# A change to a kernel

A Trainium2 kernel in raw Bass. Each change is traced through the code before it is run; then its result is given, and at the end why.

## The inputs

From the reference program:

~~~python
kernel_name = 'mk_dlrm_tower_d1_rec_r8_5defe3'
~~~

The reference program's inputs, by name, type and shape:

~~~text
r_bottom_output: float32 [512, 128]
ids: int32 [512, 26]
tbl_0: float32 [125000, 128]
tbl_1: float32 [12500, 128]
tbl_2: float32 [1000, 128]
tbl_3: float32 [12500, 128]
tbl_4: float32 [12500, 128]
tbl_5: float32 [1000, 128]
tbl_6: float32 [12500, 128]
tbl_7: float32 [12500, 128]
tbl_8: float32 [1250, 128]
tbl_9: float32 [1000, 128]
tbl_10: float32 [12500, 128]
tbl_11: float32 [1000, 128]
tbl_12: float32 [1250, 128]
tbl_13: float32 [1000, 128]
tbl_14: float32 [1250, 128]
tbl_15: float32 [12500, 128]
tbl_16: float32 [1250, 128]
tbl_17: float32 [12500, 128]
tbl_18: float32 [1000, 128]
tbl_19: float32 [1250, 128]
tbl_20: float32 [1000, 128]
tbl_21: float32 [1250, 128]
tbl_22: float32 [1000, 128]
tbl_23: float32 [1000, 128]
tbl_24: float32 [1250, 128]
tbl_25: float32 [1250, 128]
W_top1: float32 [479, 512]
b_top1: float32 [512]
W_top2: float32 [512, 256]
b_top2: float32 [256]
W_top3: float32 [256, 1]
~~~

## The kernel

This version passes the check below.

~~~python
from contextlib import ExitStack
import concourse.bass as bass
from concourse import mybir
FP32 = mybir.dt.float32
FP32R = mybir.dt.float32r
INT32 = mybir.dt.int32
ALU = mybir.AluOpType
ACT = mybir.ActivationFunctionType
def feature_slots(small, first_half, F):
    always = [f for f in range(1, F) if f not in small]
    return [0] + always + small[first_half:] + small[:first_half]
def triangle(F, CH):
    rows = [F - 1 - CH * m for m in range(F // CH)]
    return rows, [sum(rows[:m]) for m in range(len(rows))]
def dlrm_program(nc, bottom_t, ids, ids_t, tables, small, first_half, w1_pairs, w1_bottom, b1, W2, b2, W3, y_out):
    P = 128
    D, B = bottom_t.shape
    TABLES = len(tables)
    F = TABLES + 1
    TILES = B // P
    FS = 32
    GS = P // FS
    GROUPS = P // GS
    H1, H2 = W2.shape
    N1, N2 = H1 // P, H2 // P
    NR = 8
    Q = tables[small[0] - 1].shape[0] // NR
    assert all(tables[f - 1].shape[0] == NR * Q for f in small)
    PLAIN = 2
    HB = B // 2
    TH = TILES // 2
    lookups = [(0, j) for j in range(first_half)]
    lookups += [(1, j) for j in (*range(PLAIN, len(small)), *range(PLAIN))]
    LK = len(lookups)
    half_done = [first_half - 1, LK - 1]
    def splits(q):
        return q >= PLAIN and lookups[q][1] not in [j for _, j in lookups[PLAIN:q]]
    def splits_by(q):
        return sum(splits(i) for i in range(q + 1))
    loads = [q for q in range(LK) if q < PLAIN or splits(q)]
    WB = 3
    def split_no(j):
        return next(splits_by(q) for q in range(PLAIN, LK) if lookups[q][1] == j)
    def by_act(q):
        return 1 + q % 2 if splits(q) else 2
    def chunks_a(q):
        return sum(by_act(i) for i in range(q))
    def chunks_v(q):
        return NR * q - chunks_a(q)
    RA, RV = 6, 14
    RI = 5
    slots = feature_slots(small, first_half, F)
    slot_of = {f: s for s, f in enumerate(slots)}
    TU = 4
    def gathered(t):
        return slots[1:F - (first_half if t < TH else len(small))]
    def xunits(t):
        g = gathered(t)
        return [g[i:i + TU] for i in range(0, len(g), TU)]
    place = {f: k for k, f in enumerate(gathered(0))}
    GB = 4
    GU = 2 * GB
    NG = GROUPS // GU
    last = TILES - 1
    FR = 3
    CH = 3
    rows, first_row = triangle(F, CH)
    KZ = sum(rows)
    PACKS = len(rows)
    WEIGHTS = 6
    def xposes(t, u0=0, u1=F):
        return [("xpose", t, u) for u in range(u0, min(u1, len(xunits(t))))]
    def grams(t):
        return [("gram", NG * t + v) for v in range(NG)]
    def smalls(q0, q1):
        return [("small", q) for q in range(q0, q1)]
    def woven(steps, others, start=0):
        out = []
        others = list(others)
        for n, x in enumerate(steps[:-1]):
            out.append(x)
            if n >= start and others:
                out.append(others.pop(0))
        return out + others + steps[-1:]
    def named(text):
        kinds = {"s": "small", "g": "gram", "a": "layer 1", "b": "layer 2", "c": "layer 3"}
        return [("xpose", int(w[1]), int(w[2])) if w[0] == "x" else (kinds[w[0]], int(w[1:])) for w in text.split()]
    plan = named("""s0 s1 s2 x00 s3 x01 s4 x02 s5 x03 s6 x04
g0 g1 x10 g2 g3 x11 s7 s8 x12 s9 s10 x13 a0 s11 x14 b0 g4 x20 c0 s12 g5 s13 g6 x21 g7 s14 x22 x23 x24
g8 g9 x30 g10 g11 a1 x31 b1 x32 c1 x33 x34 g12 g13 g14 g15 a2 b2 c2 a3 b3 c3""")
    xsteps = [x for x in plan if x[0] in ("small", "xpose")]
    def copier(x):
        return "dve" if x[0] == "xpose" and x[1] and x[2] % 2 else "act"
    def copies_by(engine, x):
        return sum(copier(y) == engine for y in xsteps[:xsteps.index(x) + 1])
    def fills(x):
        return sum(y[0] != "small" for y in xsteps[:xsteps.index(x) + 1])
    ctx = ExitStack()
    with ctx:
        def sb(name, shape, dt=FP32):
            return ctx.enter_context(nc.sbuf_tensor(name, shape, dt))
        def pb(name, shape):
            return ctx.enter_context(nc.psum_tensor(name, shape, FP32))
        def sem(name):
            return ctx.enter_context(nc.semaphore(name))
        idx = sb("idx", [P, TILES, TABLES], INT32)
        ident = sb("ident", [P, P])
        row_int = sb("row_int", [P, NR], INT32)
        row = sb("row", [P, NR])
        minus_row = sb("minus_row", [P, NR])
        feat = sb("feat", [P, 2, len(gathered(0)), D])
        whole = sb("whole", [Q, WB, NR, D])
        hi = sb("hi", [Q, len(small), NR, D], FP32R)
        lo = sb("lo", [Q, len(small), NR, D], FP32R)
        ids_all = sb("ids_all", [Q, RI, HB], INT32)
        distance = sb("distance", [Q, HB])
        onehot_a = sb("onehot_a", [Q, RA, HB], FP32R)
        onehot_v = sb("onehot_v", [Q, RV, HB], FP32R)
        featT = sb("featT", [D, FR * P, FS])
        bottomT = sb("bottomT", [D, B])
        z = sb("z", [F, F, P])
        zT = sb("zT", [P, 2, CH, P])
        w1z = sb("w1z", [KZ, CH, H1])
        w1b = sb("w1b", [D, H1])
        w2 = sb("w2", [P, N1, H2])
        w3 = sb("w3", [P, N2])
        b1c = sb("b1c", [P, N1])
        b2c = sb("b2c", [P, N2])
        h1 = sb("h1", [P, N1, P])
        h2 = sb("h2", [P, N2, P])
        y = sb("y", [1, B])
        psX = [pb(f"psX{i}", [P, TU, P]) for i in range(2)]
        psG = [pb(f"psG{i}", [P, 2, 512]) for i in range(2)]
        psL = [pb(f"psL{i}", [P, 4, P]) for i in range(2)]
        idx_in = sem("idx_in")
        bottom_in = sem("bottom_in")
        rows_in = [[sem(f"rows_in_{t}_{u}") for u in range(len(xunits(t)))] for t in range(TILES)]
        whole_in = [sem(f"whole_in_{i}") for i in range(WB)]
        ids_in = [sem(f"ids_in_{i}") for i in range(RI)]
        weights_in = sem("weights_in")
        ident_zeroed = sem("ident_zeroed")
        ident_made = sem("ident_made")
        row_numbered = sem("row_numbered")
        row_made = sem("row_made")
        pads_zeroed = sem("pads_zeroed")
        hi_made = sem("hi_made")
        lo_made = sem("lo_made")
        distance_made = sem("distance_made")
        onehot_a_made = sem("onehot_a_made")
        onehot_v_made = sem("onehot_v_made")
        onehot_a_used = sem("onehot_a_used")
        onehot_v_used = sem("onehot_v_used")
        xfilled = sem("xfilled")
        xcopied_a = sem("xcopied_a")
        xcopied_v = sem("xcopied_v")
        gram_done = sem("gram_done")
        zcopied_a = sem("zcopied_a")
        zcopied_v = sem("zcopied_v")
        packed = [sem(f"packed_{i}") for i in range(2)]
        packed_by_pool = sem("packed_by_pool")
        l1_done = sem("l1_done")
        h1_a = sem("h1_a")
        h1_v = sem("h1_v")
        l2_done = sem("l2_done")
        h2_a = sem("h2_a")
        h2_v = sem("h2_v")
        l3_done = sem("l3_done")
        y_made = sem("y_made")
        y_out_done = sem("y_out_done")
        xcopied = {"act": xcopied_a, "dve": xcopied_v}
        block = ctx.enter_context(nc.Block())
        def gram_block(n, s):
            v = psG[n % 2][FS * s:FS * s + F, :, 0:GB * GS * F]
            return v.rearrange("i k (g s j) -> i s j k g", g=GB, s=GS)[:, s]
        def z_block(n, s):
            b0 = GS * GU * (n % NG)
            v = z[:, :, b0:b0 + GS * GU].rearrange("i j (k g s) -> i s j k g", k=2, s=GS)
            return v[:, s]
        def tileT(t):
            b0 = P * ((t + 1) % FR)
            return featT[:, b0:b0 + P, :]
        def pack(eng, t, m, done):
            eng.dma_start(zT[first_row[m]:first_row[m] + rows[m], t % 2, :, :],
                          z[CH * m + 1:F, CH * m:CH * m + CH, :]).then_inc(done, 16)
        POOL_PACKS = 3
        @block.sync
        def _(sp):
            def load_ids(q):
                h, j = lookups[q]
                if q >= RI:
                    sp.wait_ge(onehot_a_made, chunks_a(q - RI + 1))
                    sp.wait_ge(onehot_v_made, chunks_v(q - RI + 1))
                sp.dma_start(ids_all[:, q % RI], ids_t[small[j] - 1:small[j], HB * h:HB * (h + 1)].to_broadcast([Q, HB])
                             ).then_inc(ids_in[q % RI], 16)
            def load_small(q):
                l = loads.index(q)
                if l >= WB:
                    before = loads[l - WB]
                    if before < PLAIN:
                        sp.wait_ge(onehot_a_used, chunks_a(before + 1))
                        sp.wait_ge(onehot_v_used, chunks_v(before + 1))
                    else:
                        sp.wait_ge(lo_made, splits_by(before))
                sp.dma_start(whole[:, l % WB], tables[small[lookups[q][1]] - 1].rearrange("(q r) d -> q r d", r=NR)
                             ).then_inc(whole_in[l % WB], 16)
            sp.dma_start(idx[:], ids.rearrange("(t p) f -> p t f", p=P)).then_inc(idx_in, 16)
            for j in range(2):
                load_ids(j)
                load_small(j)
            load_small(2)
            for q in range(2, RI):
                load_ids(q)
            sp.dma_start(bottomT[:], bottom_t).then_inc(bottom_in, 16)
            WEIGHT_LOADS = [
                (w1z[:], w1_pairs.rearrange("(c p) n -> p c n", c=CH)),
                (w1b[:], w1_bottom),
                (w2[:], W2.rearrange("(k p) n -> p k n", p=P)),
                (w3[:], W3.rearrange("(k p) o -> p (k o)", p=P)),
                (b1c[:], b1.rearrange("(k p) -> p k", p=P)),
                (b2c[:], b2.rearrange("(k p) -> p k", p=P)),
            ]
            WEIGHTS_AFTER = first_half - 3
            def pack_tile(t):
                sp.wait_ge(zcopied_a, 2 * NG * (t + 1))
                sp.wait_ge(zcopied_v, 2 * NG * (t + 1))
                if t >= 2:
                    sp.wait_ge(l1_done, N1 * (t - 1))
                for m in range(POOL_PACKS if t == last else 0, PACKS):
                    pack(sp, t, m, packed[t % 2])
            for kind, *at in plan:
                if kind == "small":
                    q = at[0]
                    if q + WB in loads:
                        load_small(q + WB)
                    if q + RI < LK:
                        load_ids(q + RI)
                    if q == WEIGHTS_AFTER:
                        with nc.allow_non_contiguous_dma(reason="a bias or a weight column over partitions"):
                            for dst, src in WEIGHT_LOADS:
                                sp.dma_start(dst, src).then_inc(weights_in, 16)
                elif kind == "gram" and at[0] % NG == NG - 1:
                    pack_tile(at[0] // NG)
            sp.wait_ge(y_made, TILES)
            sp.dma_start(y_out.rearrange("b o -> o b"), y[0:1, :]).then_inc(y_out_done, 16)
            sp.wait_ge(y_out_done, 16)
        @block.gpsimd
        def _(pool):
            nc.gpsimd.memset(ident[:], 0.0).then_inc(ident_zeroed, 1)
            nc.gpsimd.iota(row_int[:], pattern=[[1, NR]], base=0, channel_multiplier=NR).then_inc(row_numbered, 1)
            pool.wait_ge(ident_zeroed, 1)
            nc.gpsimd.affine_select(out=ident[:], in_=ident[:], compare_op=ALU.not_equal, fill=1.0, base=0,
                                    pattern=[[-1, P]], channel_multiplier=1).then_inc(ident_made, 1)
            pool.wait_ge(idx_in, 16)
            for t in range(TILES):
                for u, unit in enumerate(xunits(t)):
                    if t >= 2:
                        pool.wait_ge(xfilled, fills(("xpose", t - 2, u)))
                    for f in unit:
                        nc.gpsimd.indirect_dma_start(
                            feat[:, t % 2, place[f], :], None, tables[f - 1],
                            bass.IndirectOffsetOnAxis(idx[:, t, f - 1:f], 0)).then_inc(rows_in[t][u], 16)
            pool.wait_ge(zcopied_a, 2 * NG * TILES)
            pool.wait_ge(zcopied_v, 2 * NG * TILES)
            pool.wait_ge(l1_done, N1 * (last - 1))
            for m in range(POOL_PACKS):
                pack(pool, last, m, packed_by_pool)
        @block.tensor
        def _(pe):
            def x_free(n):
                if n >= 2:
                    before = xsteps[n - 2]
                    pe.wait_ge(xcopied[copier(before)], copies_by(copier(before), before))
            def look_up(n, q):
                x_free(n)
                h, j = lookups[q]
                out = psX[n % 2][:, 0:TH, :].rearrange("d t b -> d (t b)")
                if q < PLAIN:
                    pe.wait_ge(whole_in[q % WB], 16)
                else:
                    pe.wait_ge(hi_made, split_no(j))
                    pe.wait_ge(lo_made, split_no(j))
                ca = by_act(q)
                for r in range(NR):
                    if r < ca:
                        k = chunks_a(q) + r
                        onehot, made, used = onehot_a[:, k % RA, :], onehot_a_made, onehot_a_used
                    else:
                        k = chunks_v(q) + r - ca
                        onehot, made, used = onehot_v[:, k % RV, :], onehot_v_made, onehot_v_used
                    pe.wait_ge(made, k + 1)
                    if q < PLAIN:
                        done = nc.tensor.matmul(out, whole[:, q % WB, r, :], onehot.bitcast(FP32),
                                                start=(r == 0), stop=(r == NR - 1))
                    else:
                        nc.tensor.matmul(out, hi[:, j, r, :], onehot, start=(r == 0), stop=False)
                        done = nc.tensor.matmul(out, lo[:, j, r, :], onehot, start=False, stop=(r == NR - 1))
                    done.then_inc(used, 1)
            def transpose(n, t, u):
                x_free(n)
                pe.wait_ge(rows_in[t][u], 16 * len(xunits(t)[u]))
                for k, f in enumerate(xunits(t)[u]):
                    done = nc.tensor.transpose(psX[n % 2][:, k, :], feat[:, t % 2, place[f], :], ident[:])
                done.then_inc(xfilled, 1)
            def gram(n):
                t, v = n // NG, n % NG
                if v == 0:
                    newest = ("xpose", t, len(xunits(t)) - 1)
                    pe.wait_ge(xcopied_a, max(copies_by("act", newest),
                                              copies_by("act", ("small", half_done[t // TH]))))
                    if copies_by("dve", newest):
                        pe.wait_ge(xcopied_v, copies_by("dve", newest))
                if n == 0:
                    pe.wait_ge(pads_zeroed, 1)
                if n >= 2:
                    pe.wait_ge(zcopied_a, 2 * (n - 1))
                    pe.wait_ge(zcopied_v, 2 * (n - 1))
                for g in range(GU):
                    b = GS * (GU * v + g)
                    four = tileT(t)[:, b:b + GS, :]
                    done = nc.tensor.matmul(psG[n % 2][:, g // GB, (g % GB) * GS * F:(g % GB + 1) * GS * F],
                                            four.rearrange("d s f -> d (s f)"), four[:, :, 0:F],
                                            start=True, stop=True)
                done.then_inc(gram_done, 1)
            def layer_1(t):
                if t == 0:
                    pe.wait_ge(weights_in, 16 * WEIGHTS)
                if t >= 1:
                    pe.wait_ge(h2_v, t)
                    pe.wait_ge(y_made, t)
                mine = POOL_PACKS if t == last else 0
                pe.wait_ge(packed[t % 2], 16 * (PACKS * (t // 2 + 1) - mine))
                if mine:
                    pe.wait_ge(packed_by_pool, 16 * mine)
                h1_read = (h1_a, h1_v)
                for o in range(N1):
                    if o >= 2:
                        pe.wait_ge(h1_read[o % 2], 2 * t + o // 2)
                    out = psL[o % 2][:, o // 2, :]
                    for c in range(CH):
                        nc.tensor.matmul(out, w1z[:, c, P * o:P * (o + 1)], zT[0:KZ, t % 2, c, :],
                                         start=(c == 0), stop=False)
                    nc.tensor.matmul(out, w1b[:, P * o:P * (o + 1)], bottomT[:, P * t:P * (t + 1)],
                                     start=False, stop=True).then_inc(l1_done, 1)
            def layer_2(t):
                pe.wait_ge(h1_a, 2 * (t + 1))
                for o in range(N2):
                    for c in range(N1):
                        if (o, c) == (0, N1 - 1):
                            pe.wait_ge(h1_v, 2 * (t + 1))
                        elif (o, c) == (0, 1):
                            pe.wait_ge(h1_v, 2 * t + 1)
                        done = nc.tensor.matmul(psL[o][:, 2, :], w2[:, c, P * o:P * (o + 1)],
                                                h1[:, c, :], start=(c == 0), stop=(c == N1 - 1))
                    done.then_inc(l2_done, 1)
            def layer_3(t):
                for c, ready in enumerate((h2_a, h2_v)):
                    pe.wait_ge(ready, t + 1)
                    done = nc.tensor.matmul(psL[0][0:1, 3, :], w3[:, c:c + 1], h2[:, c, :],
                                            start=(c == 0), stop=(c == N2 - 1))
                done.then_inc(l3_done, 1)
            pe.wait_ge(ident_made, 1)
            for kind, *at in plan:
                if kind == "small":
                    look_up(xsteps.index((kind, *at)), *at)
                elif kind == "xpose":
                    transpose(xsteps.index((kind, *at)), *at)
                elif kind == "gram":
                    gram(*at)
                elif kind == "layer 1":
                    layer_1(*at)
                elif kind == "layer 2":
                    layer_2(*at)
                else:
                    layer_3(*at)
        def copy_rows(eng_copy, t, u):
            k, s0 = len(xunits(t)[u]), slot_of[xunits(t)[u][0]]
            n = xsteps.index(("xpose", t, u))
            return eng_copy(tileT(t)[:, :, s0:s0 + k],
                            psX[n % 2][:, 0:k, :].rearrange("d f b -> d b f"))
        @block.scalar
        def _(act):
            def split_high(q):
                l, j = loads.index(q), lookups[q][1]
                act.wait_ge(whole_in[l % WB], 16 * (l // WB + 1))
                nc.scalar.activation(hi[:, j], whole[:, l % WB], ACT.Copy).then_inc(hi_made, 1)
            def make_onehot(q):
                act.wait_ge(ids_in[q % RI], 16 * (q // RI + 1))
                for r in range(by_act(q)):
                    k = chunks_a(q) + r
                    if k:
                        act.wait_ge(onehot_a_made, k)
                    nc.scalar.activation(distance[:], ids_all[:, q % RI], ACT.Abs,
                                         bias=minus_row[0:Q, r:r + 1]).then_inc(distance_made, 1)
                    act.wait_ge(distance_made, k + 1)
                    if k >= RA:
                        act.wait_ge(onehot_a_used, k - RA + 1)
                    nc.scalar.activation(onehot_a[:, k % RA, :], distance[:], ACT.Relu, bias=1.0,
                                         scale=-1.0).then_inc(onehot_a_made, 1)
            def copy_looked_up(q):
                h, j = lookups[q]
                n = xsteps.index(("small", q))
                act.wait_ge(onehot_v_used, chunks_v(q + 1))
                t = TH * h
                if q == first_half:
                    act.wait_ge(gram_done, NG * (t + TH - FR))
                b0 = P * ((t + 1) % FR)
                nc.scalar.activation(featT[:, b0:b0 + HB, slot_of[small[j]]],
                                     psX[n % 2][:, 0:TH, :].rearrange("d t b -> d (t b)"),
                                     ACT.Copy).then_inc(xcopied_a, 1)
            def copy_transposed(t, u):
                n = xsteps.index(("xpose", t, u))
                act.wait_ge(xfilled, fills(("xpose", t, u)))
                if u == 0:
                    act.wait_ge(bottom_in, 16)
                    nc.scalar.activation(tileT(t)[:, :, slot_of[0]], bottomT[:, P * t:P * (t + 1)], ACT.Copy)
                copy_rows(lambda out, in_: nc.scalar.activation(out, in_, ACT.Copy), t, u).then_inc(xcopied_a, 1)
            def copy_gram(n):
                t = n // NG
                if t and n % NG == 0:
                    act.wait_ge(packed[(t - 1) % 2], 16 * PACKS * ((t + 1) // 2))
                act.wait_ge(gram_done, n + 1)
                for s in (0, 1):
                    nc.scalar.activation(z_block(n, s), gram_block(n, s), ACT.Copy).then_inc(zcopied_a, 1)
            def layer_1(t):
                if t == 0:
                    act.wait_ge(weights_in, 16 * WEIGHTS)
                for o in (0, 2):
                    act.wait_ge(l1_done, N1 * t + o + 1)
                    nc.scalar.activation(h1[:, o, :], psL[0][:, o // 2, :], ACT.Relu,
                                         bias=b1c[:, o:o + 1]).then_inc(h1_a, 1)
            def layer_2(t):
                act.wait_ge(l2_done, N2 * t + 1)
                nc.scalar.activation(h2[:, 0, :], psL[0][:, 2, :], ACT.Relu, bias=b2c[:, 0:1]).then_inc(h2_a, 1)
            def layer_3(t):
                act.wait_ge(l3_done, t + 1)
                nc.scalar.activation(y[0:1, P * t:P * (t + 1)], psL[0][0:1, 3, :], ACT.Copy).then_inc(y_made, 1)
            act.wait_ge(row_made, 2)
            make_onehot(0)
            make_onehot(1)
            for kind, *at in plan:
                if kind == "small":
                    q, = at
                    if q + 2 < LK and splits(q + 2):
                        split_high(q + 2)
                    if q + 2 < LK:
                        make_onehot(q + 2)
                    copy_looked_up(q)
                elif kind == "xpose":
                    if copier((kind, *at)) == "act":
                        copy_transposed(*at)
                elif kind == "gram":
                    copy_gram(*at)
                elif kind == "layer 1":
                    layer_1(*at)
                elif kind == "layer 2":
                    layer_2(*at)
                else:
                    layer_3(*at)
        @block.vector
        def _(dve):
            def split_low(q):
                j = lookups[q][1]
                dve.wait_ge(hi_made, splits_by(q))
                nc.vector.tensor_tensor(lo[:, j], whole[:, loads.index(q) % WB], hi[:, j], ALU.subtract
                                        ).then_inc(lo_made, 1)
            def prepare(q):
                if splits(q):
                    split_low(q)
                dve.wait_ge(ids_in[q % RI], 16 * (q // RI + 1))
                for r in range(by_act(q), NR):
                    k = chunks_v(q) + r - by_act(q)
                    if k >= RV:
                        dve.wait_ge(onehot_v_used, k - RV + 1)
                    nc.vector.tensor_scalar(onehot_v[:, k % RV, :], ids_all[:, q % RI], row[0:Q, r:r + 1],
                                            None, ALU.is_equal).then_inc(onehot_v_made, 1)
            def copy_transposed(t, u):
                dve.wait_ge(xfilled, fills(("xpose", t, u)))
                copy_rows(nc.vector.tensor_copy, t, u).then_inc(xcopied_v, 1)
            def copy_gram(n):
                t = n // NG
                if t and n % NG == 0:
                    dve.wait_ge(packed[(t - 1) % 2], 16 * PACKS * ((t + 1) // 2))
                dve.wait_ge(gram_done, n + 1)
                for s in (2, 3):
                    nc.vector.tensor_copy(z_block(n, s), gram_block(n, s)).then_inc(zcopied_v, 1)
            def layer_1(t):
                if t == 0:
                    dve.wait_ge(weights_in, 16 * WEIGHTS)
                for o in (1, 3):
                    dve.wait_ge(l1_done, N1 * t + o + 1)
                    nc.vector.tensor_scalar(h1[:, o, :], psL[1][:, o // 2, :], b1c[:, o:o + 1], 0.0,
                                            ALU.add, ALU.max).then_inc(h1_v, 1)
            def layer_2(t):
                dve.wait_ge(l2_done, N2 * t + 2)
                nc.vector.tensor_scalar(h2[:, 1, :], psL[1][:, 2, :], b2c[:, 1:2], 0.0,
                                        ALU.add, ALU.max).then_inc(h2_v, 1)
            dve.wait_ge(row_numbered, 1)
            nc.vector.tensor_copy(row[:], row_int[:]).then_inc(row_made, 1)
            dve.wait_ge(row_made, 1)
            nc.vector.tensor_scalar(minus_row[:], row[:], -1.0, None, ALU.mult).then_inc(row_made, 1)
            nc.vector.memset(featT[:, :, F:FS], 0.0).then_inc(pads_zeroed, 1)
            prepare(0)
            for kind, *at in plan:
                if kind == "small":
                    if at[0] + 1 < LK:
                        prepare(at[0] + 1)
                elif kind == "xpose":
                    if copier((kind, *at)) == "dve":
                        copy_transposed(*at)
                elif kind == "gram":
                    copy_gram(*at)
                elif kind == "layer 1":
                    layer_1(*at)
                elif kind == "layer 2":
                    layer_2(*at)
def kernel(**inputs):
    import numpy as _np
    import concourse.bacc as _bacc
    from concourse import mybir as _mybir
    from concourse.bass_utils import run_bass_kernel_spmd as _run
    nc = _bacc.Bacc("TRN2", target_bir_lowering=False, num_devices=1)
    F = 1 + inputs["ids"].shape[1]
    table_names = [f"tbl_{i}" for i in range(F - 1)]
    small = [f for f in range(1, F) if inputs[table_names[f - 1]].shape[0] == 1000][:8]
    first_half = 7
    W1 = _np.asarray(inputs["W_top1"])
    slots, CH = feature_slots(small, first_half, F), 3
    rows, first_row = triangle(F, CH)
    w1_pairs = _np.zeros((CH, sum(rows), W1.shape[1]), W1.dtype)
    for i in range(F):
        for j in range(i + 1, F):
            f, g = sorted((slots[i], slots[j]))
            pair = f * (F - 1) - f * (f - 1) // 2 + g - f - 1
            w1_pairs[i % CH, first_row[i // CH] + j - (CH * (i // CH) + 1)] = W1[pair]
    laid_out = {
        "bottom_t": _np.asarray(inputs["r_bottom_output"]).T,
        "ids": inputs["ids"],
        "ids_t": _np.asarray(inputs["ids"]).T,
        "w1_pairs": w1_pairs.reshape(-1, W1.shape[1]),
        "w1_bottom": W1[F * (F - 1) // 2:],
        "b1": inputs["b_top1"], "W2": inputs["W_top2"], "b2": inputs["b_top2"], "W3": inputs["W_top3"],
        **{name: inputs[name] for name in table_names},
    }
    arrays, args = {}, {}
    for name, value in laid_out.items():
        a = _np.ascontiguousarray(value)
        arrays[f"in_{name}"] = a
        args[name] = nc.dram_tensor(f"in_{name}", a.shape, _mybir.dt.from_np(a.dtype), kind="ExternalInput").ap()
    y = nc.dram_tensor("out_y", (inputs["ids"].shape[0], 1), _mybir.dt.float32, kind="ExternalOutput").ap()
    dlrm_program(nc, args["bottom_t"], args["ids"], args["ids_t"], [args[n] for n in table_names], small, first_half,
                 args["w1_pairs"], args["w1_bottom"], args["b1"], args["W2"], args["b2"], args["W3"], y)
    r = _run(nc, [arrays], core_ids=[0])
    return r.results[0]["out_y"]
~~~

## The check

Each version is built for the chip and then run in the instruction-level simulator with its race detector on. The run must end, and the outputs must be finite and agree with the reference within bounds. A version can fail by a data race, a semaphore race, a deadlock, NaN or inf, wrong values, a read of memory that it has not written, or a refusal by the build. The simulator fills memory that was never written with NaN and refuses most reads of bytes that still belong to an earlier tile.

## Change 1, to the kernel above

~~~diff
--- before.py
+++ after.py
@@ -26,7 +26,7 @@
     NR = 8
     Q = tables[small[0] - 1].shape[0] // NR
     assert all(tables[f - 1].shape[0] == NR * Q for f in small)
-    PLAIN = 2
+    PLAIN = 1
     HB = B // 2
     TH = TILES // 2
     lookups = [(0, j) for j in range(first_half)]
@@ -38,7 +38,7 @@
     def splits_by(q):
         return sum(splits(i) for i in range(q + 1))
     loads = [q for q in range(LK) if q < PLAIN or splits(q)]
-    WB = 3
+    WB = 4
     def split_no(j):
         return next(splits_by(q) for q in range(PLAIN, LK) if lookups[q][1] == j)
     def by_act(q):
@@ -47,8 +47,8 @@
         return sum(by_act(i) for i in range(q))
     def chunks_v(q):
         return NR * q - chunks_a(q)
-    RA, RV = 6, 14
-    RI = 5
+    RA, RV = 6, 12
+    RI = 4
     slots = feature_slots(small, first_half, F)
     slot_of = {f: s for s, f in enumerate(slots)}
     TU = 4
@@ -142,6 +142,7 @@
         ident_made = sem("ident_made")
         row_numbered = sem("row_numbered")
         row_made = sem("row_made")
+        minus_row_made = sem("minus_row_made")
         pads_zeroed = sem("pads_zeroed")
         hi_made = sem("hi_made")
         lo_made = sem("lo_made")
@@ -204,12 +205,9 @@
                 sp.dma_start(whole[:, l % WB], tables[small[lookups[q][1]] - 1].rearrange("(q r) d -> q r d", r=NR)
                              ).then_inc(whole_in[l % WB], 16)
             sp.dma_start(idx[:], ids.rearrange("(t p) f -> p t f", p=P)).then_inc(idx_in, 16)
-            for j in range(2):
-                load_ids(j)
-                load_small(j)
-            load_small(2)
-            for q in range(2, RI):
+            for q in range(WB):
                 load_ids(q)
+                load_small(q)
             sp.dma_start(bottomT[:], bottom_t).then_inc(bottom_in, 16)
             WEIGHT_LOADS = [
                 (w1z[:], w1_pairs.rearrange("(c p) n -> p c n", c=CH)),
@@ -434,9 +432,13 @@
             def layer_3(t):
                 act.wait_ge(l3_done, t + 1)
                 nc.scalar.activation(y[0:1, P * t:P * (t + 1)], psL[0][0:1, 3, :], ACT.Copy).then_inc(y_made, 1)
-            act.wait_ge(row_made, 2)
-            make_onehot(0)
-            make_onehot(1)
+            act.wait_ge(row_numbered, 1)
+            nc.scalar.activation(minus_row[:], row_int[:], ACT.Copy, scale=-1.0).then_inc(minus_row_made, 1)
+            act.wait_ge(minus_row_made, 1)
+            for q in range(2):
+                if splits(q):
+                    split_high(q)
+                make_onehot(q)
             for kind, *at in plan:
                 if kind == "small":
                     q, = at
@@ -497,7 +499,6 @@
             dve.wait_ge(row_numbered, 1)
             nc.vector.tensor_copy(row[:], row_int[:]).then_inc(row_made, 1)
             dve.wait_ge(row_made, 1)
-            nc.vector.tensor_scalar(minus_row[:], row[:], -1.0, None, ALU.mult).then_inc(row_made, 1)
             nc.vector.memset(featT[:, :, F:FS], 0.0).then_inc(pads_zeroed, 1)
             prepare(0)
             for kind, *at in plan:
~~~

### Trace

1. The diff, hunk by hunk.
 - `PLAIN` 2→1: alters `lookups`, `splits`, `loads`, `by_act`, `split_no`, and the branches in `load_small` and `look_up`.
 - `WB` 3→4: slots of `whole`, semaphores `whole_in`.
 - `RV` 14→12: ring `onehot_v`. `RI` 5→4: ring `ids_all`, semaphores `ids_in`.
 - New semaphore `minus_row_made`.
 - SP prologue: one loop over `range(WB)` issues `load_ids(q)` and `load_small(q)`.
 - ACT prologue: waits on `row_numbered`, writes `minus_row` from `row_int`, then runs `split_high` and `make_onehot` for q = 0, 1.
 - DVE prologue: the write of `minus_row` and its second `row_made` increment go.

2. Derived lists. `lookups` is (0,0)..(0,6), then (1,1)..(1,7), then (1,0); `LK` = 15. `splits` compares j with `lookups[PLAIN:q]`: q = 1..6 are true, q = 7..12 repeat j = 1..6 and are false, q = 13 (j = 7) and q = 14 (j = 0) are true. That gives eight splits, one for each j of `hi` and `lo`. `loads` = [0,1,2,3,4,5,6,13,14]. `half_done` stays [6, 14].

3. Chunk counts. `by_act` is 2 at q = 0, then 2,1,2,1,2,1 for 1..6, 2 for 7..12, 2 at 13, 1 at 14. `chunks_a` runs 0,2,4,5,7,8,10,11,13,...,23,25,26. `chunks_v` runs 0,6,12,19,25,32,38,45,51,...,81,87,94.

4. Are all loads issued exactly once? The prologue issues small loads 0..3 and ids 0..3. `if q + WB in loads` fires at q = 0,1,2 (4,5,6), 9 (13) and 10 (14). `if q + RI < LK` gives ids 4..14 at q = 0..10. The prologue loops over `WB`, not `RI`, but both are 4, so no id row is skipped or doubled.

5. Reuse of `whole`. Load 4 (l = 4, slot 0) has `before` = 0 and waits for `onehot_a_used` 2 and `onehot_v_used` 6, which is the end of the plain lookup. Load 5 (slot 1) follows q = 1, now a split, and waits `lo_made` ≥ 1. Load 13 (l = 7, slot 3) follows q = 3 and waits ≥ 3. Load 14 (l = 8, slot 0) follows q = 4 and waits ≥ 4. The subtraction on DVE itself waits `hi_made`, so `lo_made` covers ACT's read as well. ACT's waits are 16*(l//4+1): 32 for l = 4, 48 for l = 8, matching the increments of `whole_in[0]`. No two loads of a slot are in flight together, which keeps partial DMA counts from mixing.

6. Which operand does PE read? Only q = 0 takes `whole[:, q % WB]` after `whole_in[0]` ≥ 16. For q = 1, `split_no(1)` = 1. For q = 7 (j = 1) it is 1 again, and the data is still there. For q = 13 it is 7, for q = 14 it is 8. ACT's `hi_made` order is 1 in its prologue, 2..6 at s0..s4, 13 at s11, 14 at s12; DVE's order is the same. Without the new prologue `split_high(1)` nobody would write `hi[:, 1]`, since the plan loop begins at q + 2; the loop's `if splits(q)` supplies it. DVE's `prepare(1)` does the low part at s0.

7. Ring `ids_all` at 4. `load_ids(4)` waits `onehot_a_made` ≥ 2 and `onehot_v_made` ≥ 6, the end of both readers of q = 0. `load_ids(14)` waits 19 = `chunks_a(11)` and 69 = `chunks_v(11)`, the end of q = 10. `onehot_a_made` also follows the read into `distance`, because the Relu comes after the wait on `distance_made`. ACT's waits 16*(q//4+1) agree with slot q%4.

8. Can the smaller id ring stop SP before something ACT needs? ACT at s_q needs ids q+2, issued by SP at s_(q-2); that needs the one-hots of q-2, made earlier. At g3, `pack_tile(0)` blocks SP on `zcopied_a`. SP has then issued ids up to 10. ACT up to g3 needs only ids 8 (s6), and DVE only 7. After the packs, ids 11 go out at s7 and are needed by ACT at s9. At g7 SP has issued everything for the lookups.

9. Ring `onehot_v` at 12. Two consecutive lookups need at most 6+7 = 13 slots. First trips: `prepare(1)` fills k = 6..11 without a wait; `prepare(2)` makes k = 12..18, and k = 18 needs used ≥ 7, the first DVE chunk of lookup 1. Middle: `prepare(3)`, k = 24, needs 13, the first DVE chunk of lookup 2, all of whose chunks already exist. `prepare(12)`, k = 80, needs 69 = the end of lookup 10, which precedes s11 in PE's plan. Last: `prepare(14)`, k = 93, needs 82, one chunk into lookup 13. PE's lookup q waits in `x_free` only for copies earlier in the plan, so no cycle closes. Does ACT's lookahead of two close one? `make_onehot(q+2)` needs at most `chunks_a(q+3)` - 6, which is below the end of lookup q.

10. `minus_row`. `row_int` is written by the iota with `row_numbered`; ACT waits for it. ACT reads int32 SBUF, as it does already for `ids_all`, and computes scale * in, so values are -(8p + r), exact in fp32. Copy has no pointer bias here. Its consumer reads `minus_row[0:Q, r:r+1]` as a bias. Is program order enough there? It is not: the Trainium skill, in "VectorE: DVE Perf Modes", records stale reads of a just-written ScalarE operand used as a scale. `act.wait_ge(minus_row_made, 1)` stands between them, so the completion is waited for.

11. The removed wait was `row_made` ≥ 2 on ACT. ACT reads no `row`; its only use was `minus_row`. DVE still waits `row_made` ≥ 1 before its compares. With one increment left the wait has one meaning.

12. Space in bytes per partition, D = 128, B = 512, F = 27, H1 = 512, H2 = 256. idx 416, ident 512, three row tensors 96, feat 19456, whole 16384, hi 32768, lo 32768, ids_all 4096, distance 1024, onehot_a 6144, onehot_v 12288, featT 49152, bottomT 2048, z 13824, zT 3072, w1z 6144, w1b 2048, w2 4096, w3/b1c/b2c 32, h1 2048, h2 1024, y 2048. The total is 211488; the earlier total is 210464 (+4096 -1024 -2048 = +1024). The skill's SBUF page leaves about 208 KiB (about 212,800 bytes), so about 1,300 bytes stay free, enough for rounding of the three tiny tensors. The room taken by builder constants is not printed, which leaves a small risk.

13. Values and the rest. Lookup 1 now goes through hi + lo like the other split lookups, so its precision class is already in use. `featT` reuse at q == 7 still waits `gram_done` ≥ 4, tile 0 complete; (1,1) is now first there, and later second-half writes follow it on ACT. PSUM use by step n is unchanged. One more semaphore is added, with `whole_in` and `ids_in` trading one.

14. Weighing. No ordering hole or cycle was found. The riskiest new access is the bias read of `minus_row`, closed by `act.wait_ge(minus_row_made, 1)`; next is the slot-1 refill of `whole`, closed by `sp.wait_ge(lo_made, splits_by(before))`. The tight SBUF total is the remaining doubt. The forecast is that the version passes.

Verdict before the run: it passes the check (chance of passing: 90 in 100).

### Result

The version passed the check.

## Why change 1 passed

A near version read memory that it had not written, or went out of bounds:

~~~text
RuntimeError: Attempt to read data for sbuf tensor hi (id: 13) accessed memory that's uninitialized
~~~

From that version to this one:

~~~diff
--- before.py
+++ after.py
@@ -436,6 +436,8 @@
             nc.scalar.activation(minus_row[:], row_int[:], ACT.Copy, scale=-1.0).then_inc(minus_row_made, 1)
             act.wait_ge(minus_row_made, 1)
-            make_onehot(0)
-            make_onehot(1)
+            for q in range(2):
+                if splits(q):
+                    split_high(q)
+                make_onehot(q)
             for kind, *at in plan:
                 if kind == "small":
~~~

With `PLAIN = 1`, `splits(1)` becomes true, so PE's lookup 1 reads `hi[:, 1]` and `lo[:, 1]`. The plan loop on ACT calls `split_high(q + 2)`, so its first split is q = 2. Only the new prologue, `if splits(q): split_high(q)`, writes `hi[:, 1]`. DVE follows with `prepare(1)` at s0, where `split_low(1)` waits `hi_made` ≥ 1.

The near version keeps `make_onehot(0)` and `make_onehot(1)` with no split. Its first `hi_made` increment then comes from `split_high(2)`, which fills `hi[:, 2]`. That meets the wait for 1, because a count does not say which slot was filled. `split_low(1)` then most likely makes the blamed read of `hi[:, 1]`. The message names only the tensor `hi` and uninitialized memory, not the reading instruction.

In the kernel before the change, `PLAIN = 2` protected this spot: lookups 0 and 1 read `whole` directly, and q = 2 was the first split. The deciding rule comes from the code: with `PLAIN = 1` the prologue must start the splits at 1 so that the n-th `hi_made` increment belongs to the n-th split. The message confirms what happens otherwise. The pass is a simulator result; a chip run is not run.

The trace in hindsight. The forecast was right. Step 6 decided it: it found that without the prologue's `split_high(1)` nobody would write `hi[:, 1]`, since the loop begins at q + 2, and it matched the order of increments on ACT and DVE. Step 14 ranked the bias read of `minus_row` first and left this place out, though step 6 had closed it. Recounted: `chunks_a` ends at 26 and `chunks_v` at 94, `load_ids(14)` waits for 19 and 69, and the buffers add up to 211488 bytes. The result settles step 12's doubt about builder constants: the allocation fits. It also settles, for the simulator, the 12-slot `onehot_v` ring and the ACT read of `row_int`.

To carry over. When a threshold such as `PLAIN` moves an item from a direct path to a prepared one, and the main loop prepares a fixed number of items ahead, check that the prologue prepares the items before the loop's first. A counting semaphore such as `hi_made` can be met by a later item's increment.
